# A change to a kernel

A Trainium2 kernel in raw Bass. Each change is traced through the code before it is run; then its result is given, and at the end why.

## The kernel

This version passes the check below. Parts that the changes do not touch are left out, as marked.

~~~python
import numpy as np
from contextlib import ExitStack, contextmanager
import concourse.bass as bass
from concourse import mybir
F32 = mybir.dt.float32
BF16 = mybir.dt.bfloat16
I32 = mybir.dt.int32
ALU = mybir.AluOpType
ACT = mybir.ActivationFunctionType
AX = mybir.AxisListType
P = 128
XF = 256
# ... lines 13 to 21 left out
        self.NT = -(-nodes // (14 * P)) * 14
# ... lines 23 to 29 left out
def stage(nc, tag):
    used = []
    def sem(name):
        used.append(nc.alloc_semaphore(f"{tag}_{name}"))
# ... lines 34 to 45 left out
def structure(nc, s, io, dr, keep):
    NT, NP, NI, KT, NB, ET, EP = s.NT, s.NP, s.NI, s.KT, s.NB, s.ET, s.EP
    EW = EP // P
    JB = 14
    with stage(nc, "structure") as (c, sem):
# ... lines 51 to 99 left out
        def _(sp):
# ... lines 101 to 108 left out
        def _(g):
# ... lines 110 to 137 left out
        def _(pe):
# ... lines 139 to 146 left out
            pe.transpose(pp[0][0:NT, 0:P], end[:, :], keep["ident"][:, :]).then_inc(t_out, 1)
# ... lines 148 to 150 left out
            pe.transpose(pp[0][:, 0:NT], cntT[:, :], keep["ident"][0:NT, 0:NT])
            for k in range(KT):
                pe.matmul(pp[0][:, 256 + k:257 + k], started[:, k * P:(k + 1) * P], ones_b[0:NT, :],
                          start=True, stop=True, skip_group_check=True)
# ... lines 155 to 160 left out
        def _(a):
# ... lines 162 to 168 left out
        def _(v):
# ... lines 170 to 242 left out
def masks(nc, s, dr, keep):
    NI, KT, NB = s.NI, s.KT, s.NB
    with stage(nc, "masks") as (c, sem):
        sb = lambda n, sh, dt=F32: c.enter_context(nc.sbuf_tensor(n, sh, dt))
        D, Nx, S = keep["D"], keep["Nx"], keep["S"]
# ... lines 248 to 258 left out
        both = sb("both", [1, NI])
# ... lines 260 to 270 left out
        def _(v):
# ... lines 272 to 335 left out
        def _(pe):
            pe.wait_ge(ready, 1)
            for n, (q, k0, w) in enumerate(groups):
                if n >= 3:
                    pe.wait_ge(evac, n - 2)
                for k in range(k0, k0 + w):
                    mm = pe.transpose(pt[n % 3][:, k - k0, :], (isl, srcf)[q][:, k, :], keep["ident"][:, :])
                mm.then_inc(tr, 1)
            pe.wait_ge(ready, 2)
            for m in range(3):
                pe.transpose(pt[3][0:KT, m, :], ends[:, m, :], keep["ident"][:, :])
            pe.transpose(pt[3][0:5, 3, :], ncol[:, :], keep["ident"][:, :]).then_inc(tr, 1)
        @block.sync
        def _(sp):
            sp.wait_ge(ready, 2)
            sp.dma_start(dr["tab"].rearrange("(k p) f -> p k f", p=P),
                         tab[:, :, :, :].rearrange("p k m e -> p k (m e)")).then_inc(stored, 16)
            for q in range(5):
                sp.dma_start(dr["drow"][q].rearrange("(k p) e -> p k e", p=P), drow[:, :, q, :]).then_inc(stored, 16)
            sp.wait_ge(ready, 3)
            sp.dma_start(dr["ends"].rearrange("m (k p) -> k m p", p=P), endsT[:, :, :]).then_inc(stored, 16)
            sp.wait_ge(stored, 32 + 80)
            sp.dma_start(rowt[:, :, :], dr["ends"].unsqueeze(0)).then_inc(seg, 16)
            sp.wait_ge(ready, 4)
            sp.dma_start(dr["rec"].unsqueeze(0), rec[:, :, :]).then_inc(stored, 16)
            sp.wait_ge(stored, 48 + 80)
def node_tiles(nc, eng, s, keep, b):
    return nc.values_load_multi_w_load_instructions(
        keep["jrow"][0:1, bass.ds(b * TB, TB)], engines=(eng.engine,), min_val=0, max_val=s.NT - 1,
        skip_runtime_bounds_check_because="an item's node tile is a count of tiles begun, NT at most")[1]
def over_batches(eng, NB, step):
    step(-1, 1, agg=False)
    with eng.Fori(0, (NB - 2) // 2) as turn:
        for par in (0, 1):
            step(turn, par)
    step((NB - 2) // 2, 0, ahead=False)
    step((NB - 2) // 2, 1, chain=False, ahead=False)
def attention(nc, s, H, keep, dr, table, acc, adt):
    NT, NI, NB = s.NT, s.NI, s.NB
    W = XF + 2 * H
    HT = H * TB
    D = XF // H
    QT = TB // 4
    DP = 8
    G = 4
    DG = 2 if H > 1 else 1
    DEFER = 4
    with stage(nc, f"attention{H}") as (c, sem):
        sb = lambda n, sh, dt=F32: c.enter_context(nc.sbuf_tensor(f"{n}{H}", sh, dt))
        rows = sb("rows_", [P, 2, TB, W])
        onehot = sb("onehot_", [P, 2, TB, P])
        drow = sb("drow_", [P, 2, TB, P], BF16)
        onehotT = sb("onehotT_", [P, TB, P], BF16)
        idx = sb("idx_", [P, 2, TB], I32)
        tab = sb("tab_", [HT, 2, 5, P])
        ad = sb("ad_", [P, TB, H])
        z0 = sb("z0_", [P, TB, H])
        z = sb("z_", [P, H, TB])
        loc = sb("loc_", [HT, P])
        m1 = sb("m1_", [HT, P])
        mx = sb("mx_", [HT, P])
        zm = sb("zm_", [HT, P])
        wt = sb("wt_", [HT, P])
        recs = sb("recs_", [1, 2, 3, H, SLOTS])
        carried = sb("carried_", [1, 2])
        lrow = sb("lrow_", [1, H, SLOTS])
        arow = sb("arow_", [1, H, SLOTS])
        R = sb("R_", [1, H, SLOTS])
        Q = sb("Q_", [1, H, SLOTS])
        cd = sb("cd_", [1, 2, H, TB])
        mf = sb("mf_", [1, H])
        fa = sb("fa_", [1, H])
        fe = sb("fe_", [1, H])
        hot = sb("hot_", [1, 2, P])
        scale = sb("scale_", [P, 2, H])
        pQ = [c.enter_context(nc.psum_tensor(f"pQ{i}{H}", [P, QT, P], F32)) for i in range(2)]
        pA = c.enter_context(nc.psum_tensor(f"pA{H}", [P, 512], F32))
        pS = c.enter_context(nc.psum_tensor(f"pS{H}", [P, 512], F32))
        pG = [c.enter_context(nc.psum_tensor(f"pG{i}{H}", [P, 512], F32)) for i in range(4)]
        pAD = pS[:, 0:3 * HT].rearrange("p (t m h) -> p t m h", m=3, h=H)
        pW = pA[:, 0:2 * HT].rearrange("p (m h t) -> p m h t", m=2, h=H)
# ... lines 417 to 422 stand in the diff
        drow_in = [sem("drow_in0"), sem("drow_in1")]
        tabs_used, near_ready, near_used = sem("tabs_used"), sem("near_ready"), sem("near_used")
        blank = sem("blank")
        ad_ready, z_ready, zT_ready, loc_ready = sem("ad_ready"), sem("z_ready"), sem("zT_ready"), sem("loc_ready")
        edge_ready, cd_ready, fexp_ready, cols_ready = sem("edge_ready"), sem("cd_ready"), sem("fexp_ready"), sem("cols_ready")
        scale_ready, zm_ready, wt_ready, w_rows = sem("scale_ready"), sem("zm_ready"), sem("wt_ready"), sem("w_rows")
        w_copied, max_copied, aggregated = sem("w_copied"), sem("max_copied"), sem("aggregated")
        weighed_dve, weighed_act = sem("weighed_dve"), sem("weighed_act")
        ad_summed = sem("ad_summed")
        added, rescaled, grown, vec = sem("added"), sem("rescaled"), sem("grown"), sem("vec_")
        pool_passed, pe_passed = sem("pool_passed"), sem("pe_passed")
        TAB_DMAS = 16 * (H + 2)
        block = c.enter_context(nc.Block())
        @block.sync
        def _(sp):
            def load(b, par, turn):
                if turn is not None:
                    sp.wait_ge(gath_in[par], turn * 16 * TB + 16 * TB)
                sp.dma_start(idx[:, par, :], keep["src"][:, bass.ds(b * TB, TB)]).then_inc(idx_in[par], 16)
                if turn is not None:
                    sp.wait_ge(near_ready, b * DP - DP)
                sp.dma_start(drow[0:5, par, :, :], dr["drow"][:, bass.ds(b * TB, TB), :]).then_inc(drow_in[par], 16)
                if turn is not None:
                    sp.wait_ge(tabs_used, b - 1)
                for h in range(H):
                    sp.dma_start(tab[h * TB:(h + 1) * TB, par, :, :].rearrange("t m e -> t (m e)"),
                                 dr["tab"][bass.ds(b * TB, TB), :]).then_inc(tabs_in[par], 16)
                rec = dr["rec"][bass.ds(b, 1), :]
                sp.dma_start(recs[:, par, :, :, :],
                             rec[:, 0:3 * SLOTS].rearrange("o (m k) -> o m k", m=3).unsqueeze(2)
                             .to_broadcast([1, 3, H, SLOTS])).then_inc(tabs_in[par], 16)
                sp.dma_start(carried[:, par:par + 1], rec[:, REC - 1:REC]).then_inc(tabs_in[par], 16)
            sp.wait_ge(blank, 1)
            load(0, 0, None)
            load(1, 1, None)
            with sp.Fori(0, (NB - 2) // 2) as turn:
                for par in (0, 1):
                    load(turn * 2 + (2 + par), par, turn)
        @block.gpsimd
        def _(g):
            def gather(par, turn):
                g.wait_ge(idx_in[par], 16 if turn is None else turn * 16 + 32)
                for k in range(TB):
                    if turn is not None:
                        g.wait_ge(aggregated, turn * 2 * TB + (par * TB + k + 1))
                        g.sem_inc(pool_passed, 1)
                    g.indirect_dma_start(
                        out=rows[:, par, k, 0:XF + H], out_offset=None, in_=table,
                        in_offset=bass.IndirectOffsetOnAxis(ap=idx[:, par, k:k + 1], axis=0),
                    ).then_inc(gath_in[par], 16)
            gather(0, None)
            gather(1, None)
            with g.Fori(0, (NB - 2) // 2) as turn:
                for par in (0, 1):
                    gather(par, turn)
        @block.tensor
        def _(pe):
            def spans(n, par, q):
                i = n * DP + (QT + q)
                pe.wait_ge(near_used, i - 1)
                for k in range(q * QT, (q + 1) * QT):
                    mm = pe.matmul(pQ[q % 2][:, k - q * QT, :], drow[:, par, k, :], keep["nrow"][:, :],
                                   start=True, stop=True, skip_group_check=True)
                mm.then_inc(near_ready, 1)
            def spans_T(m, par, q, at=None, first=False):
                if q == 0:
                    pe.wait_ge(drow_in[par], 16 if first else at * 16 + 32)
                if not first or q >= 2:
                    pe.wait_ge(near_used, m * DP + (q - 1))
                pe.matmul(pQ[q % 2][:, :, :].rearrange("p k e -> p (k e)"), keep["nrow"][:, :],
                          drow[:, par, q * QT:(q + 1) * QT, :].rearrange("p k e -> p (k e)"),
                          start=True, stop=True).then_inc(near_ready, 1)
            def destinations(m, tiles):
                for k in range(TB):
                    if k % QT == 0:
                        pe.wait_ge(near_used, m * DP + (k // QT + 1))
                    mm = pe.matmul(pAD[:, k, :, :].rearrange("p m h -> p (m h)"), onehotT[:, k, :],
                                   adt[:, bass.ds(tiles[k], 1), :, :].rearrange("p o m h -> p (o m h)"),
                                   start=True, stop=True, skip_group_check=True)
                mm.then_inc(ad_ready, 1)
            def aggregate(b, par, ks):
                for k in ks:
                    if k % QT == 0:
                        pe.wait_ge(near_used, b * DP + (QT + k // QT + 1))
                    if k % G == 0 and k < DG * G:
                        pe.wait_ge(weighed_dve, b * DG + (DG + k // G + 1))
                    elif k >= DG * G:
                        pe.wait_ge(weighed_act, b * (TB - DG * G) + (k - DG * G + 1))
# ... lines 511 to 516 stand in the diff
                    tiles = node_tiles(nc, pe, s, keep, n + 1)
                if chain:
                    spans(n, 1 - par, 0)
                    spans(n, 1 - par, 1)
# ... lines 521 to 532 stand in the diff
                    pe.transpose(psE[:, HT:2 * HT], loc[:, P - 1:P],
                                 keep["ident"][0:HT, 0:HT]).then_inc(edge_ready, 1)
                if ahead:
# ... lines 536 to 541 stand in the diff
                    pe.transpose(psC[:, 1:2], cd[:, 1, :, :].rearrange("o h t -> o (h t)"),
                                 keep["ident"][0:1, 0:1]).then_inc(cols_ready, 1)
                    pe.wait_ge(fexp_ready, n + 1)
                    pe.wait_ge(weighed_dve, n * DG + DG)
                    pe.wait_ge(max_copied, n + 1)
                    pe.sem_inc(pe_passed, 1)
                    pe.matmul(psF, hot[:, 0, :], fe[:, :], start=True, stop=False, skip_group_check=True)
                    pe.matmul(psF, hot[:, 1, :], keep["ones"][0:1, 0:H], start=False, stop=True,
                              skip_group_check=True).then_inc(cols_ready, 1)
                if ahead:
# ... lines 552 to 557 stand in the diff
                    pe.transpose(pW[:, 0, :, :].rearrange("p h t -> p (h t)"), wt[:, :], keep["ident"][0:HT, 0:HT])
                    pe.transpose(pW[:, 1, :, :].rearrange("p h t -> p (h t)"), mx[:, :],
                                 keep["ident"][0:HT, 0:HT]).then_inc(w_rows, 1)
                if ahead:
                    destinations(n + 1, tiles)
            pe.sem_inc(cols_ready, 1)
            pe.sem_inc(w_rows, 1)
            for q in range(4):
                spans_T(0, 0, q, first=True)
            destinations(0, node_tiles(nc, pe, s, keep, 0))
            over_batches(pe, NB, step)
        @block.scalar
        def _(a):
            def hots(n, par, qs):
                for q in qs:
                    a.wait_ge(near_ready, n * DP + (QT + q + 1))
                    a.activation(onehot[:, par, q * QT:(q + 1) * QT, :].rearrange("p k e -> p (k e)"),
                                 pQ[q % 2][:, :, :].rearrange("p k e -> p (k e)"), ACT.Relu).then_inc(near_used, 1)
            def hots_T(m, qs, first=False):
                for q in qs:
                    a.wait_ge(near_ready, m * DP + (q + 1))
                    if q == 0 and not first:
                        a.wait_ge(ad_ready, m)
                    a.activation(onehotT[:, q * QT:(q + 1) * QT, :].rearrange("p k e -> p (k e)"),
                                 pQ[q % 2][:, :, :].rearrange("p k e -> p (k e)"), ACT.Relu).then_inc(near_used, 1)
            def step(n, par, ahead=True):
                a.wait_ge(added, n * TB + (4 - TB) if not isinstance(n, int) or n else 4)
                hots(n, par, range(4))
                if ahead:
                    hots_T(n + 1, (0, 1))
                a.wait_ge(cd_ready, n + 1)
                a.wait_ge(cols_ready, n * 2 + 1)
                a.activation(fe[:, :], fa[:, :], ACT.Exp).then_inc(fexp_ready, 1)
                a.wait_ge(cols_ready, n * 2 + 3)
                a.activation(scale[:, par, :], psF, ACT.Copy).then_inc(scale_ready, 1)
                if ahead:
                    hots_T(n + 1, (2, 3))
                a.wait_ge(zm_ready, n + 1)
                a.wait_ge(w_rows, n + 1)
                a.activation(wt[:, :], zm[:, :], ACT.Exp).then_inc(wt_ready, 1)
                a.wait_ge(w_rows, n + 2)
                a.activation(rows[:, par, :, XF:XF + H], pW[:, 0, :, :].rearrange("p h t -> p t h"),
                             ACT.Copy).then_inc(w_copied, 1)
                a.wait_ge(w_copied, n + 1)
                for k in range(DG * G, TB):
                    for h in range(H):
                        at = rows[:, par, k, h * D:(h + 1) * D]
                        ins = a.activation(at, at, ACT.Copy, scale=rows[:, par, k, XF + h:XF + h + 1])
                    ins.then_inc(weighed_act, 1)
            hots_T(0, range(4), first=True)
            step(0, 0)
            with a.Fori(0, (NB - 2) // 2) as turn:
                step(turn * 2 + 1, 1)
                step(turn * 2 + 2, 0)
            step(NB - 1, 1, ahead=False)
        @block.vector
        def _(v):
            OPS = 12
            def linked(n, between):
                def done(ins, k):
                    ins.then_inc(vec, 1)
                    between()
                    v.wait_ge(vec, n * OPS + (k + 2))
                return done
            def scores(n, par, half, between):
                done = linked(n, between)
                v.wait_ge(ad_ready, n + 1)
                v.tensor_reduce(ad[:, :, :].unsqueeze(3), pAD.rearrange("p t m h -> p t h m"),
                                AX.X, ALU.add).then_inc(ad_summed, 1)
                between()
                v.wait_ge(ad_summed, n + 1)
                v.wait_ge(gath_in[par], half * 16 * TB + 16 * TB)
                done(v.tensor_tensor(z0[:, :, :], rows[:, par, :, XF:XF + H], ad[:, :, :], ALU.add), 1)
                zv = z0[:, :, :].rearrange("p t h -> p h t")
                v.scalar_tensor_tensor(out=z[:, :, :], in0=zv, scalar=0.2, in1=zv,
                                       op0=ALU.mult, op1=ALU.max).then_inc(z_ready, 1)
            def local_maxima(n, par, half, between):
                done = linked(n, between)
                v.wait_ge(tabs_in[par], half * TAB_DMAS + TAB_DMAS)
                v.wait_ge(zT_ready, n + 1)
# ... lines 638 to 675 left out
            def weight(n, par):
                v.wait_ge(w_copied, n + 1)
                v.tensor_tensor(rows[:, par, :, XF + H:W], pW[:, 1, :, :].rearrange("p h t -> p t h"),
# ... lines 679 to 693 left out
            def add(b, par, tiles, k):
# ... lines 695 to 697 left out
                at = acc[:, bass.ds(tiles[k], 1), 0:W].rearrange("p o w -> p (o w)")
                v.tensor_tensor(at, at, pG[k % 4][:, 0:W], ALU.add).then_inc(added, 1)
            def step(turn, par, agg=True, chain=True, ahead=True):
                b, n, npar, half = turn * 2 + par, turn * 2 + (par + 1), 1 - par, turn + par
# ... lines 702 to 731 left out
class At:
    def __init__(self, turn, k, per=2):
        self.turn, self.k, self.per = turn, k, per
        self.n = turn * per + k
        self.par = k % 2
        self.slot = k % per
        self.half = turn + k // per
    def plus(self, d):
        return At(self.turn, self.k + d, self.per)
def steps(eng, first, loop_first, loop_end, end, step, per=2):
    for n in range(first, loop_first):
        step(At(0, n, per), n)
    turns = max(0, (loop_end - loop_first) // per)
    if turns:
        with eng.Fori(0, turns) as turn:
            for k in range(per):
                step(At(turn, loop_first + k, per), None)
    for n in range(loop_first + per * turns, end):
        step(At(0, n, per), n)
def edge_scan(nc, s, io, dr):
# ... lines 752 to 757 left out
    with stage(nc, "edge_scan") as (c, sem):
# ... lines 759 to 765 left out
        ident = c.enter_context(nc.sbuf_tensor("ident_ef", [P, P], F32))
# ... lines 767 to 778 left out
        def _(sp):
# ... lines 780 to 796 left out
        def _(g):
# ... lines 798 to 801 left out
        def _(pe):
            def turn_rows(at, i):
                pe.wait_ge(scanned, at.n * NC + (i + 3))
                pe.sem_inc(passed, 1)
                for r in range(RPC):
                    pe.wait_ge(copied, at.n * (NC * RPC) + (i * RPC + r + 1))
                    pe.sem_inc(passed, 1)
                    for k in range(PT):
                        e0 = i * CH + (r * PT + k) * P
                        for m in range(2):
                            mm = pe.transpose(pR[(i * RPC + r) % 4][:, k, m * EF:(m + 1) * EF],
                                              run[:, at.par, m, e0:e0 + P], ident[0:EF, 0:EF])
# ... lines 814 to 835 left out
        def _(a):
# ... lines 837 to 856 left out
        def _(v):
# ... lines 858 to 872 left out
            v.tensor_scalar(ident[:, :], ident_i[:, :], 0.0, None, ALU.is_equal).then_inc(setup, 1)
# ... lines 874 to 884 left out
def node_mlp(nc, s, io, dr, keep):
    NT, NS = s.NT, s.NT // 2
# ... lines 887 to 892 left out
    with stage(nc, "node_mlp") as (c, sem):
        sb = lambda n, sh, dt=F32: c.enter_context(nc.sbuf_tensor(n, sh, dt))
        pb = lambda n: c.enter_context(nc.psum_tensor(n, [P, 512], F32))
# ... lines 896 to 926 left out
        pHT, pF0, pF1, pM2, pG, pGo = pb("pHT"), pb("pF0"), pb("pF1"), pb("pM2"), pb("pG_"), pb("pGo")
# ... lines 928 to 950 left out
        def all_steps(eng, step, first=-1):
            steps(eng, first, LOOP, LOOP_END, NS + 1, step)
        @block.sync
        def _(sp):
# ... lines 955 to 984 left out
        def _(g):
# ... lines 986 to 998 left out
            all_steps(g, step, first=0)
        @block.tensor
        def _(pe):
            pe.wait_ge(w_in, 16 * 10)
            for k in range(HC):
                mm = pe.matmul(pM1[0][:, k:k + 1], w1u[:, k * P:(k + 1) * P], u0[:, :], start=True, stop=True,
                               skip_group_check=True)
            mm.then_inc(bias_ready, 1)
            pe.wait_ge(ready, 1)
            def step(at, n):
# ... lines 1009 to 1021 left out
                if n is None or n >= 1:
                    for t in range(2):
                        pe.wait_ge(h1_ready, prev.n * 2 + (t + 1))
                        pe.wait_ge(gt_copied, prev.n * 2 + (t + 1))
                        for i in range(2):
                            mm = pe.transpose(pG[:, i * P:(i + 1) * P], h1[:, t, i * P:(i + 1) * P], keep["ident"][:, :])
# ... lines 1028 to 1033 left out
                if n is None or n + 1 < NS:
# ... lines 1035 to 1038 left out
                    for t in range(2):
                        for i in range(2):
                            pe.transpose(pHT[:, i * N2 + t * P:i * N2 + (t + 1) * P],
                                         hrow[:, nxt.par, t, i * P:(i + 1) * P], keep["ident"][:, :])
                        for i in range(3):
                            out = (pF0, pF0, pF1)[i][0:EF, (i % 2) * N2 + t * P:(i % 2) * N2 + (t + 1) * P]
                            mm = pe.transpose(out, feat[:, nxt.par, t, i * EF:(i + 1) * EF], keep["ident"][:, :])
                    mm.then_inc(t_ready, 1)
                if mlp:
                    pe.wait_ge(m1_copied, at.n * HC + (HC + 2))
                    pe.wait_ge(x1_ready, at.n + 1)
                    for t in range(2):
                        for k in range(HC):
                            mm = pe.matmul(pM2[:, t * XF:(t + 1) * XF], hid[:, at.par, k, t * P:(t + 1) * P], w2[:, k, :],
                                           start=(k == 0), stop=(k == HC - 1), skip_group_check=True)
# ... lines 1054 to 1056 left out
        def _(a):
# ... lines 1058 to 1093 left out
        def _(v):
# ... lines 1095 to 1143 left out
            def step(at, n):
# ... lines 1145 to 1158 left out
                if back:
                    for t in range(2):
                        v.wait_ge(gt_ready, prev.n * 2 + (t + 1))
                        v.tensor_copy(h1T[:, t, :, :].rearrange("p i n -> p (i n)"), pG[:, 0:N2]).then_inc(gt_copied, 1)
# ... lines 1163 to 1167 left out
                        v.tensor_copy(keep["als"][:, bass.ds(prev.n * 2 + t, 1), :].rearrange("p o h -> p (o h)"),
# ... lines 1169 to 1180 left out
def open_layer(nc, s, H, keep, adt):
    NT = s.NT
    with stage(nc, f"open_layer{H}") as (c, sem):
# ... lines 1184 to 1187 left out
        def _(v):
# ... lines 1189 to 1195 left out
def close_layer(nc, s, H, io, dr, keep, acc, last):
    NT = s.NT
# ... lines 1198 to 1202 left out
    with stage(nc, f"close_layer{H}") as (c, sem):
        sb = lambda n, sh, dt=F32: c.enter_context(nc.sbuf_tensor(f"{n}_cl{H}", sh, dt))
        pb = lambda n: c.enter_context(nc.psum_tensor(f"{n}_cl{H}", [P, 512], F32))
# ... lines 1206 to 1244 left out
        def _(sp):
# ... lines 1246 to 1272 left out
        def _(g):
# ... lines 1274 to 1291 left out
        def _(pe):
            def step(at, n):
# ... lines 1294 to 1297 left out
                for i in range(2):
                    mm = pe.transpose(pT[prev.par][:, i * P:(i + 1) * P], h2[:, prev.par, i * P:(i + 1) * P],
                                      keep["ident"][:, :])
# ... lines 1301 to 1311 left out
        def _(a):
# ... lines 1313 to 1315 left out
            def step(at, n):
# ... lines 1317 to 1322 left out
                if n is None or n >= 2:
# ... lines 1324 to 1327 left out
                    for name, col in (("als", XF), ("ald", XF + 1)):
# ... lines 1329 to 1341 left out
        def _(v):
            chain = Chain(v, vec)
            cnt = keep["cnt"]
            als, ald = keep["als"][:, :, 0:H], keep["ald"][:, :, 0:H]
# ... lines 1346 to 1348 left out
            chain(v.tensor_tensor(es[:, :, :], als, ald, ALU.add))
# ... lines 1350 to 1398 left out
def setup(nc, s, keep):
    with stage(nc, "setup") as (c, sem):
# ... lines 1401 to 1405 left out
        def _(g):
# ... lines 1407 to 1411 left out
        def _(v):
            v.wait_ge(filled, 3)
            v.tensor_scalar(keep["ident"][:, :], diag[:, :], 0.0, None, ALU.is_equal).then_inc(filled, 1)
# ... lines 1415 to 1417 left out
def clear(nc, acc, NT):
    with stage(nc, "clear") as (c, sem):
# ... lines 1420 to 1422 left out
        def _(g):
# ... lines 1424 to 1426 left out
        def _(v):
            v.memset(acc[:, NT // 2:NT, :], 0.0).then_inc(high, 1)
            v.wait_ge(high, 1)
def gnn_layer_then_gat(nc, s, io):
# ... lines 1431 to 1436 left out
    with ExitStack() as c:
        sb = lambda n, sh, dt=F32: c.enter_context(nc.sbuf_tensor(n, sh, dt))
        keep = dict(ident=sb("k_ident", [P, P]), ident_b=sb("k_ident_b", [P, P], BF16), iota=sb("k_iota", [P, P], BF16), ones=sb("k_ones", [P, 16]),
# ... lines 1440 to 1442 left out
                    als=sb("k_als", [P, s.NT, H1]), ald=sb("k_ald", [P, s.NT, H1]),
# ... lines 1444 to 1486 left out
~~~

## The check

Each version is built for the chip and then run in the instruction-level simulator with its race detector on. The run must end, and the outputs must be finite and agree with the reference within bounds. A version can fail by a data race, a semaphore race, a deadlock, NaN or inf, wrong values, a read of memory that it has not written, or a refusal by the build. The simulator fills memory that was never written with NaN and refuses most reads of bytes that still belong to an earlier tile.

## Change 1, to the kernel above

~~~diff
--- before.py
+++ after.py
@@ -417,6 +417,7 @@
         psF = pA[:, 400:400 + H]
         psZ, psE, psC = pS[0:HT, 0:P], pS[0:1, P:P + 2 * HT], pS[0:HT, 300:302]
         fwd, zt = pS[0:HT, 0:P], pS[0:HT, 384:384 + P]
+        spare = keep["als"][:, :, :].rearrange("p t h -> p (t h)")[:, 0:512 - W]
         gath_in = [sem("gath_in0"), sem("gath_in1")]
         idx_in = [sem("idx_in0"), sem("idx_in1")]
         tabs_in = [sem("tabs_in0"), sem("tabs_in1")]
@@ -511,6 +512,9 @@
                     pe.wait_ge(added, b * TB + (k + 1))
                     pe.matmul(pG[k % 4][:, 0:W], onehot[:, par, k, :], rows[:, par, k, :],
                               start=True, stop=True).then_inc(aggregated, 1)
+            def busy(times):
+                for _ in range(times):
+                    pe.matmul(pG[3][:, W:512], keep["ident"][:, :], spare, start=True, stop=True, skip_group_check=True)
             def step(turn, par, agg=True, chain=True, ahead=True):
                 b, n = turn * 2 + par, turn * 2 + (par + 1)
                 if ahead:
@@ -521,12 +525,14 @@
                 if agg:
                     aggregate(b, par, range(TB))
                 if chain:
+                    busy(2)
                     pe.wait_ge(z_ready, n + 1)
                     pe.sem_inc(pe_passed, 1)
                     pe.transpose(psZ, z[:, :, :].rearrange("p h t -> p (h t)"),
                                  keep["ident"][:, :]).then_inc(zT_ready, 1)
                     spans(n, 1 - par, 2)
                     spans(n, 1 - par, 3)
+                    busy(1)
                     pe.wait_ge(loc_ready, n + 1)
                     pe.sem_inc(pe_passed, 1)
                     pe.transpose(psE[:, 0:HT], loc[:, 0:1], keep["ident"][0:HT, 0:HT])
@@ -536,6 +542,7 @@
                     spans_T(n + 1, par, 0, turn)
                     spans_T(n + 1, par, 1)
                 if chain:
+                    busy(2)
                     pe.wait_ge(cd_ready, n + 1)
                     pe.sem_inc(pe_passed, 1)
                     pe.transpose(psC[:, 0:1], cd[:, 0, :, :].rearrange("o h t -> o (h t)"), keep["ident"][0:1, 0:1])
@@ -552,6 +559,7 @@
                     spans_T(n + 1, par, 2)
                     spans_T(n + 1, par, 3)
                 if chain:
+                    busy(1)
                     pe.wait_ge(wt_ready, n + 1)
                     pe.wait_ge(scale_ready, n + 1)
                     pe.sem_inc(pe_passed, 1)
~~~

### Trace

1. Hunks in order.
 - Hunk 1 adds `spare`, a flat view of `keep["als"]`, columns 0 to 512 - W, float32 in SBUF.
 - Hunk 2 adds `busy(times)`: matmuls from `keep["ident"]` and `spare` into `pG[3][:, W:512]`, with no wait and no increment.
 - Hunk 3 puts `busy(2)` between `aggregate` and `wait_ge(z_ready, n + 1)`, and `busy(1)` before the `loc_ready` wait.
 - Hunk 4 puts `busy(2)` before the `cd_ready` wait.
 - Hunk 5 puts `busy(1)` before the `wt_ready` wait.

2. Is the `spare` operand legal and written? `W = XF + 2 * H`, so H = 1 gives 254 columns, and H = 4, for instance, gives 248. Moving and stationary operands are both float32 in SBUF, K is 128, and the output has 512 - W columns. Both sides agree if `NT * H1` is at least 254. The definitions of NT's input and of H1 are left out, so that size stays unsettled and no fault is claimed from it.
   The bytes of `als` come from `v.tensor_copy(keep["als"][:, bass.ds(prev.n * 2 + t, 1), :]...` in `node_mlp`, two tiles a step over NS = NT/2 steps, which covers all NT tiles before the attention stage. The printed attention lines do not write `als`.

3. Does the output stay inside the bank? `pG[3]` is `[P, 512]` float32, 2048 bytes, one whole bank. Columns W to 511 end exactly at its edge. The aggregate result lies in 0 to W - 1, so the bytes are disjoint.

4. Does `start=True` harm an open accumulation? The Trainium skill's PSUM page says such a matmul clears the written bits of the whole bank but not the data. The aggregate matmul into `pG[3]` is itself `start=True, stop=True`, so no later matmul adds to it. The sums in columns 0 to W - 1 keep their values, and repeated busy writes overwrite each other in queue order. Values are therefore not the problem.

5. Who else touches bank `pG[3]`? In `add`, VectorE executes `v.tensor_tensor(at, at, pG[k % 4][:, 0:W], ALU.add).then_inc(added, 1)`. With TB a multiple of 4, as `QT = TB // 4` implies, k = TB - 1 uses `pG[3]`.

6. Counts for `added`. ScalarE's first step waits for 4 and PE's `aggregate` waits for `b * TB + (k + 1)`. At b = 0, k = 0 this is 1, and k = 3 needs 4. That fits four starting credits; at k = 7 the wait is 8, meaning four real adds, k = 0 to 3, are over. So each reuse of a bank waits for its add four tiles earlier. With TB = 16, the wait at b = 0, k = 15 is 16: twelve real adds, the last of them k = 11. Add k = 15 raises the count to 20.

7. First trip, `step(-1, 1, agg=False)`: n = 0, no aggregate yet. The busy writes precede the first real product in `pG[3]` on the same queue, so no aggregate result is being read.

8. Second trip, turn 0, par 0: b = 0, n = 1. PE issues k = 15 into `pG[3]`, incrementing `aggregated`. Then `busy(2)` runs at once. Could an earlier wait cover add k = 15? The nearest is the `added >= 16` from step 6, which is short of 20. The next wait, `z_ready >= 2`, comes after `busy(2)`. VectorE's read can start once aggregate k = 15 completes, exactly while the busy matmuls write the same bank and all four quadrants. In the opposite direction, busy itself increments nothing for add 15 to wait on.

9. Do disjoint columns excuse this? The same PSUM page says no: a TensorE write and a VectorE read in one bank and quadrant collide even at different addresses. The kernel's own waits follow that unit: `pe.wait_ge(max_copied, n + 1)` guards `psF` at columns 400 onward against a read of `pW`, and `pe.wait_ge(scale_ready, n + 1)` guards `pW` against the read of `psF`, although those columns are disjoint.

10. Middle and last trips. At b = 2, k = 15 the wait is 48, while add 15 of that batch gives 52; the same gap of four recurs every batch. In the final `chain=False` step no busy is issued. The later busy calls at `loc_ready`, `cd_ready` and `wt_ready` come after some vector handshakes, but the VectorE body that interleaves adds is left out, so their order stays open. The first `busy(2)` does not depend on it.

11. Can it hang? `busy` neither waits nor changes a semaphore, and the existing totals are unchanged. No cycle or semaphore race appears.

12. Weighing: the unordered pair in step 8 is met first, in the first batch with aggregation, on every schedule. The unseen size of `als` is a lesser chance of a build refusal. The forecast is a PSUM bank conflict between the busy matmul and the add of tile TB - 1 on `pG[3]`, reported as a data race.

Verdict before the run: it fails with a data race (chance of passing: 14 in 100).

### Result

The version failed with a data race.

~~~text
PsumBankConflict: PSUM bank conflict (core 0): DVE READ(pG34) and the earlier PE WRITE(pG34) both use PSUM bank 7, partitions 0-31, and nothing orders them: the earlier instruction is PE instruction #7323 and engine DVE is only synchronized with PE instructions through #7314.
Prior Instruction I-6082 :  PE Matmult out=[dt.float32@pG34_set+264:[[512, 128], [1, 248]]] in=[dt.float32@k_als_set:[[392, 128], [1, 248]], dt.float32@k_ident_set:[[128, 128], [1, 128]]] start_tensor_calc=True stop_tensor_calc=True tile_size=(128, 128) tile_position=(0, 0) 
Current Instruction I-7360 : DVE TensorTensor out=[dt.float32@acc_set:R[DVE_tmp_7365][[25872, 128], [1, 264]]] in=[dt.float32@acc_set:R[DVE_tmp_7365][[25872, 128], [1, 264]], dt.float32@pG34_set:[[512, 128], [1, 264]]] op=AluOpType.add  update:S[attention4_added]++1
~~~

## Trying a fix

Step 8 found this fault: PE #7323 (I-6082) is a `busy` matmul into `pG34`, 248 columns from 264, and I-7360 is the VectorE add reading that bank, synchronized only through #7314. The repair tried here uses a bank `near_used` returns to PE: `pQ[0]`, at all four calls.

~~~diff
--- before.py
+++ after.py
@@ -513,7 +513,9 @@
                     pe.matmul(pG[k % 4][:, 0:W], onehot[:, par, k, :], rows[:, par, k, :],
                               start=True, stop=True).then_inc(aggregated, 1)
-            def busy(times):
+            def busy(times, used):
+                pe.wait_ge(near_used, used)
                 for _ in range(times):
-                    pe.matmul(pG[3][:, W:512], keep["ident"][:, :], spare, start=True, stop=True, skip_group_check=True)
+                    pe.matmul(pQ[0][:, :, :].rearrange("p k e -> p (k e)")[:, W:512], keep["ident"][:, :], spare,
+                              start=True, stop=True, skip_group_check=True)
             def step(turn, par, agg=True, chain=True, ahead=True):
                 b, n = turn * 2 + par, turn * 2 + (par + 1)
@@ -526,5 +528,5 @@
                     aggregate(b, par, range(TB))
                 if chain:
-                    busy(2)
+                    busy(2, n * DP + (QT + 1))
                     pe.wait_ge(z_ready, n + 1)
                     pe.sem_inc(pe_passed, 1)
@@ -533,5 +535,5 @@
                     spans(n, 1 - par, 2)
                     spans(n, 1 - par, 3)
-                    busy(1)
+                    busy(1, n * DP + (QT + 3))
                     pe.wait_ge(loc_ready, n + 1)
                     pe.sem_inc(pe_passed, 1)
@@ -543,5 +545,5 @@
                     spans_T(n + 1, par, 1)
                 if chain:
-                    busy(2)
+                    busy(2, n * DP + (DP + 1 if ahead else QT + 3))
                     pe.wait_ge(cd_ready, n + 1)
                     pe.sem_inc(pe_passed, 1)
@@ -560,5 +562,5 @@
                     spans_T(n + 1, par, 3)
                 if chain:
-                    busy(1)
+                    busy(1, n * DP + (DP + 3 if ahead else QT + 3))
                     pe.wait_ge(wt_ready, n + 1)
                     pe.wait_ge(scale_ready, n + 1)
~~~

Each count covers the last ScalarE read of `pQ[0]` before its call, and the next read waits for a later PE product. ScalarE reaches every count without the handshake that follows: `hots` needs only earlier adds, and `hots_T` products already issued. With `ahead=False` the counts stay at `QT + 3`. The new risk is a deadlock through the left-out starting credits of `added` at n = 0, which looks small; the full bank is rewritten before use. Chance of passing: 88 in 100.

The patched version passed the check.

The pass confirms that the `near_used` waits order filler in `pQ[0]` and that the run ends, as the forecast guessed from left-out credits of `added`; no chip ran it. It cures the fault and keeps all six fillers. The price is an added PE wait for ScalarE before each handshake; with `ahead=False` the last two such waits are already covered by the second. The forecast's "`hots` needs only earlier adds" is false: it also awaits `near_ready`. `hots_T` needs more than issued products: its first quarter awaits `ad_ready`, and quarters 2 and 3 stand behind ScalarE's waits for `cd_ready` and `cols_ready`. PE meets those before the fourth call, so no cycle follows. With `ahead=False` only the last three calls use `QT + 3`; the first call's count is always `n * DP + (QT + 1)`. The opening sentence, that step 8 found this fault, holds for the kind of conflict, but the message's numbers do not fit the call of step 8, as the hindsight explains. No call was tested alone.

## Why change 1 failed

By the Trainium skill's PSUM page, accesses by two engines to one bank and quadrant need an order even when their columns differ. Before the change, PE's next write to a `pG` bank was the next aggregate into it, behind `pe.wait_ge(added, b * TB + (k + 1))`, which covers the bank's last add. On a chip, the page reports `PSUM_COLLISION`, status 1004 and mostly wrong read data when such accesses overlap.

The trace in hindsight. The forecast was right. The counts of step 6 and the missing wait named in step 8 led to it, and step 9 correctly refused disjoint columns as an excuse.

The four starting credits of step 6 were inferred from printed waits, and its TB = 16 was an assumption; the lines setting both are left out. Step 10 left the later `busy` calls open, and the message does not name the call it met. The add of tile TB - 1 must await its own aggregate, and `busy(2)` follows that aggregate directly, yet #7323 is nine past #7314. With `QT` at 4 and waits not counted, nine fits `busy(1)` before `loc_ready`: the transpose that increments `zT_ready`, eight `spans` matmuls, then the filler. On that reading VectorE had already synchronized past the first `busy(2)`, so step 8's claim that nothing ordered that pair, and the claims of steps 10 and 12 that rest on it, would be wrong for the reported add. The VectorE lines that would settle this are left out. The patched version moves all four calls out of `pG[3]`, so that question no longer matters to the repair. The `als` size doubted in steps 2 and 12 is settled: the message gives a row of 392 columns, above the 248 used there and the 254 that H = 1 needs.

To carry over. When filler matmuls are added to unused columns of a PSUM bank, check that the last access by another engine to that bank and those quadrants is ordered before the filler, and that the filler is ordered before that engine's next access.
